# A change to a kernel

A Trainium2 kernel in Tile. Each change is traced through the code before it is run; then its result is given, and at the end why.

## The inputs

From the reference program:

~~~python
kernel_name = 'mk_decoder_preln_d2_seqx_r8_a07fb5'
~~~

The reference program's inputs, by name, type and shape:

~~~text
x: float32 [1, 1024, 128]
ctx_768: float32 [1, 6404, 96]
L0_attn_w_q: float32 [128, 128]
L0_attn_w_k: float32 [128, 128]
L0_attn_w_v: float32 [128, 128]
L0_attn_w_o: float32 [128, 128]
L0_xattn_wq: float32 [128, 128]
L0_xattn_bq: float32 [128]
L0_xattn_wk: float32 [96, 128]
L0_xattn_bk: float32 [128]
L0_xattn_wv: float32 [96, 128]
L0_xattn_bv: float32 [128]
L0_xattn_wo: float32 [128, 128]
L0_xattn_bo: float32 [128]
L0_ffn_rw1: float32 [128, 512]
L0_ffn_rb1: float32 [512]
L0_ffn_rw2: float32 [512, 8]
L0_ffn_rb2: float32 [8]
L0_ffn_W1: float32 [8, 128, 512]
L0_ffn_b1: float32 [8, 512]
L0_ffn_W2: float32 [8, 512, 128]
L0_ffn_b2: float32 [8, 128]
L1_attn_Wq: float32 [128, 128]
L1_attn_bq: float32 [128]
L1_attn_Wdown: float32 [128, 32]
L1_attn_bdown: float32 [32]
L1_attn_Wup: float32 [32, 256]
L1_attn_bup: float32 [256]
L1_attn_Wout: float32 [128, 128]
L1_attn_bout: float32 [128]
L1_xattn_w_q: float32 [128, 1024]
L1_xattn_w_kv: float32 [96, 2048]
L1_xattn_w_out: float32 [1024, 128]
L1_xattn_b_out: float32 [128]
L1_ffn_Wg: float32 [128, 8]
L1_ffn_bg: float32 [8]
L1_ffn_W1: float32 [8, 128, 512]
L1_ffn_W2: float32 [8, 512, 128]
L1_ffn_W3: float32 [8, 128, 512]
~~~

## The kernel

This version passes the check below. Parts that the changes do not touch are left out, as marked.

~~~python
from collections import deque
from contextlib import ExitStack
import numpy as np
import concourse.bass as bass
import concourse.tile as tile
from concourse import mybir
from concourse.masks import make_identity
FP = mybir.dt.float32
FPR = mybir.dt.float32r
BF = mybir.dt.bfloat16
I32 = mybir.dt.int32
AF = mybir.ActivationFunctionType
ALU = mybir.AluOpType
AX = mybir.AxisListType
PSUM = bass.MemoryType.PSUM
DRAM = bass.MemoryType.DRAM
T = 1024
TH = 512
E = 128
H = 16
HP = 8
DH = 8
SK = 6404
NKT = 51
CTX = 96
NE = 8
FF = 512
NC = FF // 128
EPS = 1e-5
D_LO = 1e-26
D_HI = 1e30
VW = 168
NFLAG = 32
ISQ8 = float(1.0 / np.sqrt(np.float32(8.0)))
NEG = -3.0e38
def ktile(j, s):
    return min(128, s - 128 * j)
class Task:
    def __init__(self, gen):
        self.gen, self.done = gen, False
    def step(self):
        if not self.done:
            try:
                next(self.gen)
            except StopIteration:
                self.done = True
    def finish(self):
        while not self.done:
            self.step()
class Decoder:
    def __init__(self, tc, io, out, exact_max, flags=None):
        self.tc, self.nc, self.io, self.out = tc, tc.nc, io, out
        self.exact = exact_max
        self.flags = flags
        self.nflag = 0
        self.pre = "g_" if exact_max else "f_"
        self.tasks = deque()
    def pool(self, ctx, name, bufs=1, **kw):
        if "space" not in kw:
            kw["reuse_waits"] = "tile"
        return ctx.enter_context(self.tc.tile_pool(name=self.pre + name, bufs=bufs, **kw))
    def mm(self, out, lhsT, rhs, start=True, stop=True, **kw):
        self.nc.tensor.matmul(out=out, lhsT=lhsT, rhs=rhs, start=start, stop=stop, **kw)
    def sc(self, name="sc"):
        return self.ps.tile([128, 2, 512], FP, name=name, tag="sc")
    def bank(self, name="acc"):
        return self.pa.tile([128, 512], FP, name=name, tag="acc")
    def wk(self, i, name, dtype=FP):
        return self.wkp.tile([128, TH], dtype, name=name, tag=f"s{i}")
    def spawn(self, gen):
        t = Task(gen)
        self.tasks.append(t)
        return t
    def tick(self, n=1):
        for _ in range(n):
            while self.tasks and self.tasks[0].done:
                self.tasks.popleft()
            if self.tasks:
                self.tasks[0].step()
    def need(self, *tasks):
        for t in tasks:
            t.finish()
    def run(self):
        with ExitStack() as ctx:
            self.setup(ctx)
            with ExitStack() as cr:
                with ExitStack() as cb:
                    self.open_l0(cb)
                    with ExitStack() as cq:
                        self.open_a0(cq)
                        pre = [Task(self.a0_pre(h)) for h in range(2)]
                        kv0 = [Task(self.k0_steps()), Task(self.v0_steps())]
                        pre[0].step()
                        self.init_l0()
                        self.need(pre[0])
                        self.load_ops(self.a0, 0, TH, 0)
                        self.need(pre[1])
                        self.load_ops(self.a0, 0, TH, 4)
                        self.tasks.extend(kv0)
                        self.attend8(0, TH, True, self.a0, tick=1, lag=2,
                                     ahead=lambda: self.load_ops(self.a0, 1, T, 0))
                        self.need(kv0[0])
                        pre = Task(self.chain(self.tail8(0, self.a0), self.x0_pre(0)))
# ... lines 104 to 135 left out
    def chain(self, *gens):
        for g in gens:
            yield from g
    def pause(self, n):
        for _ in range(n):
            yield
    def store(self, h):
        self.nc.sync.dma_start(
            out=self.out.rearrange("o (t p) d -> p (o t) d", p=128)[:, 4 * h:4 * h + 4, :], in_=self.x[h])
    def setup(self, ctx):
# ... lines 146 to 150 left out
        self.wkp = self.pool(ctx, "wk", bufs=1)
# ... lines 152 to 154 left out
        self.xT = [None, None]
        self.xn = [None, None]
        xin = self.io["x"].rearrange("o (t p) d -> p (o t) d", p=128)
        for h in range(2):
            self.x[h] = self.xp.tile([128, 4, E], FP, name="x", tag=f"x{h}")
            (nc.sync if h == 0 else nc.scalar).dma_start(out=self.x[h], in_=xin[:, 4 * h:4 * h + 4, :])
        self.ident = c.tile([128, 128], FP, name="ident")
        make_identity(nc, self.ident)
        self.ones = c.tile([128, 128], FP, name="ones")
        nc.vector.memset(self.ones, 1.0)
        self.onesb = c.tile([128, 128], BF, name="onesb")
        nc.vector.memset(self.onesb, 1.0)
        self.mhalf = c.tile([128, 4], FP, name="mhalf")
        nc.vector.memset(self.mhalf, -0.5)
        self.half = c.tile([128, 1], FP, name="half")
        nc.vector.memset(self.half, 0.5)
        bf = c.tile([128, H, DH], FP, name="blkf")
# ... lines 172 to 176 left out
        self.blk = c.tile([128, 128], BF, name="blk")
        nc.vector.tensor_copy(self.blk, bf.rearrange("p h d -> p (h d)"))
        self.half2 = c.tile([128, 32], BF, name="half2")
# ... lines 180 to 182 left out
    def new_flag(self):
        f = self.flags[:, self.nflag:self.nflag + 1]
        self.nflag += 1
        return f
    def bcast_row(self, pool, ap, n, name):
        t = pool.tile([128, n], FP, name=name)
        self.nc.sync.dma_start(out=t, in_=ap.rearrange("(o d) -> o d", o=1).broadcast_to([128, n]))
        return t
    def load(self, pool, name, shape, eng=None):
        t = pool.tile(shape, FP, name=name)
        (eng or self.nc.sync).dma_start(out=t, in_=self.io[name])
        return t
    def norm_steps(self, h):
        nc = self.nc
        x = self.x[h]
        st = self.lnp.tile([128, 4, 6], FP, name="ln_st", tag=f"st{h}")
        mv = self.lnp.tile([128, 4, 2], FP, name="ln_mv", tag=f"mv{h}")
        ve = self.lnp.tile([128, 4], FP, name="ln_ve", tag=f"ve{h}")
        rs = self.lnp.tile([128, 4], FP, name="ln_rs", tag=f"rs{h}")
        xn = self.lnp.tile([128, 4, E], FP, name="ln_xn", tag=f"xn{h}")
        xT = self.lnp.tile([128, TH], FP, name="ln_xT", tag=f"xT{h}")
        for t in range(4):
            nc.vector.bn_stats(out=st[:, t, :], in_=x[:, t, :])
        for t in range(4):
            nc.vector.bn_aggr(out=mv[:, t, :], in_=st[:, t, :])
        nc.gpsimd.tensor_scalar(ve, mv[:, :, 1], EPS, None, ALU.add)
        nc.gpsimd.tensor_tensor(rs, ve, self.mhalf, ALU.pow)
        yield
        for t in range(4):
            nc.vector.tensor_scalar(xn[:, t, :], x[:, t, :], mv[:, t, 0:1], rs[:, t:t + 1],
                                    ALU.subtract, ALU.mult)
        yield
        tp = self.sc("tp")
        for t in range(4):
            nc.tensor.transpose(tp[:, 0, 128 * t:128 * t + 128], xn[:, t, :], self.ident)
        nc.vector.tensor_copy(xT, tp[:, 0, :])
        self.xn[h], self.xT[h] = xn, xT
        yield
    def split3(self, dst, src, tmp):
        nc = self.nc
        nc.vector.tensor_copy(dst[:, 0, :], src)
        nc.vector.tensor_tensor(tmp, src, dst[:, 0, :], ALU.subtract)
        nc.vector.tensor_copy(dst[:, 1, :], tmp)
        nc.vector.tensor_tensor(dst[:, 2, :], tmp, dst[:, 1, :], ALU.subtract)
    def write_q(self, aug, q4):
        dma = self.nc.sync.dma_start
        dma(out=aug[:, 0:3, :], in_=q4[:, 0:3, :])
        dma(out=aug[:, 3:5, :], in_=q4[:, 0:2, :])
        dma(out=aug[:, 5:7, :], in_=q4[:, 0:4:3, :])
    def write_k(self, aug, k4, eng=None):
        dma = (eng or self.nc.sync).dma_start
        n = k4.shape[-1]
        dma(out=aug[:, 0:3, :], in_=k4[:, 0:1, :].broadcast_to([128, 3, n]))
        dma(out=aug[:, 3:5, :], in_=k4[:, 1:2, :].broadcast_to([128, 2, n]))
        dma(out=aug[:, 5:7, :], in_=k4[:, 2:4, :])
    def head_norms(self, src, n, dst):
        sq = self.wkp.tile([128, TH], BF, name="sq", tag="sq")
        self.nc.gpsimd.tensor_tensor(sq[:, 0:n], src, src, ALU.mult)
        t = self.sc("nm")
        self.mm(t[:, 0, 0:n], self.blk, sq[:, 0:n])
        self.nc.vector.tensor_reduce(dst, t[:, 0, 0:n], AX.X, ALU.max)
        return t[:, 0, 0:n]
    def shift_row(self, q2, qmx, kmx, dst):
        nc = self.nc
        s = [self.wkp.tile([128, 1], FP, name=f"sh{i}") for i in range(5)]
        nc.vector.tensor_scalar(s[0], qmx, 1e-30, None, ALU.max)
        nc.vector.tensor_tensor(s[1], kmx, s[0], ALU.mult)
        nc.vector.reciprocal(s[2], s[0])
        nc.vector.tensor_tensor(s[2], kmx, s[2], ALU.mult)
        nc.gpsimd.tensor_tensor(s[3], s[1], self.half, ALU.pow)
        nc.gpsimd.tensor_tensor(s[4], s[2], self.half, ALU.pow)
        nc.vector.tensor_scalar(s[3], s[3], -0.0625, None, ALU.mult)
        nc.vector.tensor_scalar(s[4], s[4], -0.0625, None, ALU.mult)
        nc.vector.tensor_scalar(dst, q2, s[4], s[3], ALU.mult, ALU.add)
    def q_steps(self, L, h, qT, kmx):
        nc = self.nc
        q4 = self.wkp.tile([128, 4, TH], BF, name="q4", tag="q4")
        tmp = self.wk(6, "tmp")
        self.split3(q4, qT, tmp)
        yield
        if self.exact:
            nc.vector.memset(q4[:, 3, :], 0.0)
        else:
            mq = self.wkp.tile([128, 1], FP, name="mq", tag="mq")
            q2 = self.head_norms(qT, TH, mq)
            yield
            self.shift_row(q2, mq, kmx, q4[:, 3, :])
        self.write_q(L["qa"][h], q4)
        yield
    def open_l0(self, ctx):
        nc, io = self.nc, self.io
        sp = self.pool(ctx, "l0")
        kp = self.pool(ctx, "l0_k")
        t2 = self.pool(ctx, "l0_t2", bufs=2)
        dp = self.pool(ctx, "l0_d", space=DRAM)
        self.ctxT = kp.tile([CTX + 1, SK], FP, name="ctxT")
        n = 4
        w = SK // n
        for i in range(n):
            (nc.gpsimd if i % 2 else nc.sync).dma_start(out=self.ctxT[:, i * w:(i + 1) * w],
                                                        in_=io["ctxT"][:, i * w:(i + 1) * w])
        Kt = [kp.tile([128, SK], BF, name=f"kt{i}") for i in range(2)]
        Qt = [kp.tile([128, 2, TH], BF, name=f"qt{i}") for i in range(2)]
        c = dict(t2=t2, K=Kt, sp=sp, loads=0)
        self.a0 = dict(c, name="a0", ops={}, batch=4)
        self.x0 = dict(c, name="x0", ops={}, batch=1, Q=Qt)
        for L, s in ((self.a0, T), (self.x0, SK)):
            L["ka"] = dp.tile([128, 7, s], BF, name=L["name"] + "_ka")
            L["qa"] = [dp.tile([128, 7, TH], BF, name=f"{L['name']}_qa{h}") for h in range(2)]
            L["od"] = [dp.tile([HP, 4, 32, TH], FP, name=f"{L['name']}_od{h}") for h in range(2)]
        if self.exact:
            self.gp = self.pool(ctx, "l0_g")
            self.gd = self.pool(ctx, "l0_gd", bufs=2, space=DRAM)
        w = self.load(sp, "a0_w", [128, 4, E], nc.scalar)
        self.kvw = self.load(sp, "x0_wkv", [CTX + 1, 2, E], nc.scalar)
        self.a0["w"], self.a0["wo"] = w, w[:, 3, :]
        self.a0["bo"] = None
        x0w = self.load(sp, "x0_w", [128, 2, E])
        self.x0["wq"], self.x0["wo"] = x0w[:, 0, :], x0w[:, 1, :]
        self.x0["bq"] = self.load(sp, "x0_bq", [128, 1])
        self.x0["bo"] = self.bcast_row(sp, io["x0_bo"], E, "x0_bo")
        self.a0["mx"] = [sp.tile([128, 2], FP, name=f"a0_mx{h}") for h in range(2)]
        self.x0["kmax"] = sp.tile([128, 16], FP, name="x0_kmax")
        self.a0["V"] = [sp.tile([128, 4, VW], FP, name=f"va{h}") for h in range(2)]
        self.V0 = sp.tile([128, NKT, VW], FP, name="V0")
    def open_a0(self, ctx):
        qp = self.pool(ctx, "a0_q")
        self.a0["Q"] = [qp.tile([128, 4, 2, TH], BF, name=f"qb{i}") for i in range(2)]
    def init_l0(self):
        nc = self.nc
        for i in range(2):
            nc.vector.memset(self.a0["Q"][i], 0.0)
            for b in (32, 96):
                nc.gpsimd.memset(self.a0["K"][i][b:b + 32, :], 0.0)
        for h in range(2):
            nc.gpsimd.memset(self.a0["V"][h], 1.0)
        for i in range(2):
            nc.gpsimd.memset(self.x0["Q"][i], 0.0)
        nc.gpsimd.memset(self.V0, 1.0)
    def v_view(self, V):
        return V[:, :, 0:144].rearrange("p t (h n) -> p t h n", n=9)[:, :, :, 0:8]
    def a0_pre(self, h):
        nc, L = self.nc, self.a0
        yield from self.norm_steps(h)
        xT, w = self.xT[h], L["w"]
        pj = self.sc("pj")
        for i in (1, 0):
            self.mm(pj[:, i, :], w[:, i, :], xT)
        c4 = L["t2"].tile([128, 2, 4, TH], BF, name="k4", tag="k4")
        r = L["t2"].tile([128, 2, TH], FP, name="kr", tag="kr", bufs=1)
        nc.scalar.copy(c4[:, :, 0, :], pj)
        nc.vector.tensor_tensor(r, pj, c4[:, :, 0, :], ALU.subtract)
        if not self.exact:
            sq = L["t2"].tile([128, 2, TH], BF, name="ksq", tag="ksq", bufs=1)
            nc.scalar.activation(sq, pj, AF.Square)
        yield
        nc.gpsimd.memset(c4[:, 1, 3, :], 1.0)
        nc.vector.tensor_copy(c4[:, :, 1, :], r)
        nc.vector.tensor_tensor(c4[:, :, 2, :], r, c4[:, :, 1, :], ALU.subtract)
        self.write_k(L["ka"][:, :, TH * h:TH * h + TH], c4[:, 1], nc.gpsimd)
        yield
        if self.exact:
            nc.vector.memset(c4[:, 0, 3, :], 0.0)
        else:
            nm = self.sc("nm")
            for i in (1, 0):
                self.mm(nm[:, i, :], self.blk, sq[:, i, :])
            mx = L["mx"][h]
            nc.vector.tensor_reduce(mx, nm, AX.X, ALU.max)
            if h:
                nc.vector.tensor_tensor(mx[:, 1:2], L["mx"][0][:, 1:2], mx[:, 1:2], ALU.max)
            self.shift_row(nm[:, 0, :], mx[:, 0:1], mx[:, 1:2], c4[:, 0, 3, :])
        self.write_q(L["qa"][h], c4[:, 0])
        yield
        pv = self.sc("pv")
        for t in range(4):
            self.mm(pv[:, 0, 128 * t:128 * t + 128], xT[:, 128 * t:128 * t + 128], w[:, 2, :])
        nc.scalar.copy(self.v_view(L["V"][h]), pv[:, 0, :].rearrange("p (t h d) -> p t h d", t=4, d=DH))
        yield
    def k0_steps(self):
        nc, L = self.nc, self.x0
        w = self.kvw
        nch = (SK + T - 1) // T
        for c in range(nch):
            n = min(T, SK - T * c)
            sl = slice(T * c, T * c + n)
            pj = self.sc("pk").rearrange("p a b -> p (a b)")
            for q in range(0, n, 512):
                e = min(n, q + 512)
                self.mm(pj[:, q:e], w[:, 0, :], self.ctxT[:, T * c + q:T * c + e])
            k4 = L["t2"].tile([128, 4, T], BF, name="k4", tag="k4")
            r = L["t2"].tile([128, T], FP, name="kr", tag="kr", bufs=1)
            nc.scalar.copy(k4[:, 0, 0:n], pj[:, 0:n])
            nc.gpsimd.memset(k4[:, 3, 0:n], 1.0)
            yield
            nc.vector.tensor_tensor(r[:, 0:n], pj[:, 0:n], k4[:, 0, 0:n], ALU.subtract)
            if not self.exact:
                sq = L["t2"].tile([128, T], BF, name="ksq", tag="ksq", bufs=1)
                nc.gpsimd.tensor_tensor(sq[:, 0:n], k4[:, 0, 0:n], k4[:, 0, 0:n], ALU.mult)
            yield
            nc.vector.tensor_copy(k4[:, 1, 0:n], r[:, 0:n])
            nc.vector.tensor_tensor(k4[:, 2, 0:n], r[:, 0:n], k4[:, 1, 0:n], ALU.subtract)
            self.write_k(L["ka"][:, :, sl], k4[:, :, 0:n])
            yield
            if not self.exact:
                t = self.sc("nm").rearrange("p a b -> p (a b)")
                for q in range(0, n, 512):
                    e = min(n, q + 512)
                    self.mm(t[:, q:e], self.blk, sq[:, q:e])
                nc.vector.tensor_reduce(L["kmax"][:, c:c + 1], t[:, 0:n], AX.X, ALU.max)
        if not self.exact:
            km = L["sp"].tile([128, 1], FP, name="x0_km")
            nc.vector.tensor_reduce(km, L["kmax"][:, 0:nch], AX.X, ALU.max)
            L["km"] = km
    def v0_steps(self):
        nc, w = self.nc, self.kvw
        vv = self.v_view(self.V0)
        for j0 in range(0, NKT, 4):
            pv = self.sc("pv")
            js = range(j0, min(j0 + 4, NKT))
            for j in js:
                kw = ktile(j, SK)
                self.mm(pv[0:kw, 0, 128 * (j - j0):128 * (j - j0) + 128], self.ctxT[:, 128 * j:128 * j + kw],
                        w[:, 1, :])
            full = sum(ktile(j, SK) == 128 for j in js)
            pr = pv[:, 0, :].rearrange("p (t h d) -> p t h d", t=4, d=DH)
            eng = nc.vector.tensor_copy if (j0 // 4) % 2 else nc.scalar.copy
            if full:
                eng(vv[:, j0:j0 + full], pr[:, 0:full])
            if full < len(js):
                kw = ktile(js[-1], SK)
                eng(vv[0:kw, js[-1]], pr[0:kw, full])
            yield
    def x0_pre(self, h):
        nc, L = self.nc, self.x0
        yield from self.norm_steps(h)
        pj = self.sc("pj")
        self.mm(pj[:, 0, :], L["wq"], self.xT[h])
        qT = self.wk(4, "qT")
        nc.vector.tensor_scalar(qT, pj[:, 0, :], L["bq"], None, ALU.add)
        yield
        yield from self.q_steps(L, h, qT, L.get("km"))
    def load_ops(self, L, h, s, p):
        if (h, p) in L["ops"]:
            return L["ops"][(h, p)]
        dma = self.nc.sync.dma_start
        kr = L["ka"].rearrange("p g n -> (p g) n")
        qr = L["qa"][h].rearrange("p g n -> (p g) n")
        i = L["loads"] % 2
        L["loads"] += 1
        Kt, Qt = L["K"][i], L["Q"][i]
        n = L["batch"]
        for hh in range(2):
            b = slice(64 * hh, 64 * hh + 56)
            if n == 1:
                r = slice(56 * (2 * p + hh), 56 * (2 * p + hh) + 56)
                dma(out=Qt[b, hh, :], in_=qr[r, :])
                dma(out=Kt[b, 0:s], in_=kr[r, 0:s])
            else:
                r = slice(112 * p, 112 * (p + n))
                q4 = qr[r, :].rearrange("(a c r) n -> c r a n", c=2, r=56)[hh]
                k4 = kr[r, 0:s].rearrange("(a c r) n -> c r a n", c=2, r=56)[hh]
                dma(out=Qt[b, :, hh, :], in_=q4)
                dma(out=Kt[b, 0:n * s].rearrange("r (a n) -> r a n", a=n), in_=k4)
        for k in range(n):
            L["ops"][(h, p + k)] = (Kt[:, k * s:(k + 1) * s], Qt if n == 1 else Qt[:, k])
        return L["ops"][(h, p)]
    def attend8(self, h, s, causal, L, tick=1, lag=1, ahead=None):
        nc = self.nc
        nk = (s + 127) // 128
        if L["name"] == "x0":
            Vt = lambda j: (self.V0, j)
        else:
            Vt = lambda j: (L["V"][j // 4], j % 4)
        groups = [(p, [j for j in (j0, j0 + 1) if j < nk]) for p in range(HP) for j0 in range(0, nk, 2)]
        npg = (nk + 1) // 2
        lastj = [max(j for j in range(nk) if j % 2 == r) for r in range(2)]
        accs, P = {}, {}
        def fetch(p):
            if p < HP:
                return self.load_ops(L, h, s, p)
            if ahead is not None:
                ahead()
        def offset(j):
            return max(0, 128 * j - TH * h) if causal else 0
        def scores(i):
# ... lines 469 to 472 left out
            for j in js:
# ... lines 474 to 477 left out
                t = P[(i, j)] = self.pp.tile([128, 2, TH], FP, name="P", tag="P")
# ... lines 479 to 486 left out
        def pv(i):
# ... lines 488 to 491 left out
            for hh in range(2):
                for j in js:
                    kw = ktile(j, s)
                    off = offset(j) if j >= 2 else 0
                    g = 32 * (2 * hh + j % 2)
                    c = 9 * (2 * p + hh)
                    V, jj = Vt(j)
                    self.mm(a[g:g + 32, off:TH], V[0:kw, jj, c:c + 32], P[(i, j)][0:kw, hh, off:TH],
# ... lines 500 to 502 left out
            if i % npg == npg - 1:
                ae = L["t2"].tile([128, TH], FP, name="ae", tag="ae")
# ... lines 505 to 515 left out
    def tail8(self, h, L):
# ... lines 517 to 537 left out
        xn = self.xp.tile([128, 4, E], FP, name="x", tag=f"x{h}")
# ... lines 539 to 543 left out
    def check_den(self, den, lo, hi):
        if self.exact:
            return
        nc = self.nc
        a, b = self.wk(6, "ck_a"), self.wk(7, "ck_b")
        nc.gpsimd.tensor_scalar(a, den, lo, None, ALU.is_ge)
        nc.gpsimd.tensor_scalar(b, den, hi, None, ALU.is_le)
        nc.gpsimd.tensor_tensor(a, a, b, ALU.mult)
        nc.vector.tensor_reduce(self.new_flag(), a, AX.X, ALU.min)
    def max_rows8(self, h, s, causal, Kt, Qt):
        nc = self.nc
        for hh in range(2):
            b = 64 * hh
            m = self.gp.tile([128, 4], FP, name="mx")
            for t in range(4):
                lim = TH * h + 128 * (t + 1) if causal else s
                nch = (lim + 1023) // 1024
                mc = self.gp.tile([128, 8], FP, name="mc")
                for c in range(nch):
                    w = min(1024, lim - 1024 * c)
                    sc = self.sc().rearrange("p a b -> p (a b)")
                    for q in range(0, w, 512):
                        ww = min(512, w - q)
                        self.mm(sc[:, q:q + ww], Qt[b:b + 56, hh, 128 * t:128 * t + 128],
                                Kt[b:b + 56, 1024 * c + q:1024 * c + q + ww])
                    src = sc
                    if causal:
                        src = self.gp.tile([128, 1024], FP, name="msb")
                        nc.scalar.copy(src[:, 0:w], sc[:, 0:w])
                        nc.gpsimd.affine_select(out=src[:, w - 128:w], in_=src[:, w - 128:w], pattern=[[-1, 128]],
                                                compare_op=ALU.is_ge, fill=NEG, base=0, channel_multiplier=1)
                    nc.vector.tensor_reduce(mc[:, c:c + 1], src[:, 0:w], AX.X, ALU.max)
                nc.vector.tensor_reduce(m[:, t:t + 1], mc[:, 0:nch], AX.X, ALU.max)
            self.neg_rows(self.gp, self.gd, m, [Qt[b + 7 * i + 6:b + 7 * i + 7, hh, :] for i in range(3)])
    def neg_rows(self, pool, dpool, m, dst):
        nc = self.nc
        nm = pool.tile([128, 4], FP, name="nm_a")
        tmp = pool.tile([128, 4], FP, name="nm_t")
        s3 = pool.tile([128, 3, 4], BF, name="nm_b")
        f3 = pool.tile([128, 3, 4], FP, name="nm_f")
        nc.vector.tensor_scalar(nm, m, -1.0, None, ALU.mult)
        self.split3(s3, nm, tmp)
        nc.vector.tensor_copy(f3, s3)
        tp = self.sc("nmp")
        nc.tensor.transpose(tp[0:12, 0, 0:128], f3.rearrange("p a b -> p (a b)"), self.ident)
        tb = pool.tile([12, 128], BF, name="nm_o")
        nc.vector.tensor_copy(tb, tp[0:12, 0, 0:128])
        d = dpool.tile([12, 128], BF, name="nm_d")
        nc.sync.dma_start(out=d, in_=tb)
        for i in range(3):
            nc.sync.dma_start(out=dst[i], in_=d[4 * i:4 * i + 4, :].rearrange("(o b) n -> o (b n)", o=1))
    def gates(self, pool, lg, bias, tri):
        nc = self.nc
        sh = [128, 4, NE, NE]
        s3 = [128, 4, NE]
        s = pool.tile(s3, FP, name="g_s")
        nc.vector.tensor_tensor(s, lg, bias.unsqueeze(1).broadcast_to(s3), ALU.add)
        gt = pool.tile(sh, FP, name="g_gt")
        ge = pool.tile(sh, FP, name="g_ge")
# ... lines 603 to 608 left out
        rk = pool.tile(s3, FP, name="g_rk")
        nc.vector.tensor_reduce(rk, gt, AX.X, ALU.add)
        m = pool.tile([128, 4], FP, name="g_m")
        nc.vector.tensor_reduce(m, s, AX.X, ALU.max)
        d = pool.tile(s3, FP, name="g_d")
        nc.vector.tensor_tensor(d, s, m.unsqueeze(2).broadcast_to(s3), ALU.subtract)
        ex = pool.tile(s3, FP, name="g_e")
        nc.scalar.activation(ex, d, AF.Exp)
        nc.vector.scalar_tensor_tensor(ex, rk, 1.5, ex, ALU.is_lt, ALU.mult)
        dn = pool.tile([128, 4], FP, name="g_dn")
        nc.vector.tensor_reduce(dn, ex, AX.X, ALU.add)
        rd = pool.tile([128, 4], FP, name="g_rd")
        nc.vector.reciprocal(rd, dn)
        g = pool.tile(s3, FP, name="gate")
        nc.vector.tensor_tensor(g, ex, rd.unsqueeze(2).broadcast_to(s3), ALU.mult)
        return g
    def tri_mask(self, pool):
        nc = self.nc
        t = pool.tile([128, NE, NE], FP, name="tri")
        nc.gpsimd.memset(t, 1.0)
        nc.gpsimd.affine_select(out=t, in_=t, pattern=[[1, NE], [-1, NE]], compare_op=ALU.is_gt, fill=0.0,
                                base=0, channel_multiplier=0)
        return t
    def gate_T(self, pool, g):
        gp = self.sc("gT")
        for t in range(4):
            self.nc.tensor.transpose(gp[0:NE, 0, 128 * t:128 * t + 128], g[:, t, :], self.ident)
        gT = pool.tile([NE, TH], FP, name="gateT")
        self.nc.vector.tensor_copy(gT, gp[0:NE, 0, :])
        return gT
    def open_ffn0(self, ctx):
        io = self.io
        kw = dict(side="right")
        wp = self.pool(ctx, "f0_w", **kw)
        F = self.f0 = dict(we=self.pool(ctx, "f0_we", bufs=3, **kw), e={})
# ... lines 644 to 651 left out
    def open_ffn0_rest(self, ctx):
        F = self.f0
        F["hp"] = self.pool(ctx, "f0_h", bufs=2, side="right")
        F["tp"] = self.pool(ctx, "f0_t", side="right")
    def expert0(self, hf, e):
        F = self.f0
        if e >= NE:
            hf, e = hf + 1, e - NE
        if hf < 2 and (hf, e) not in F["e"]:
            t = F["e"][(hf, e)] = F["we"].tile([128, 2, FF], FP, name="we", tag="we")
            self.nc.sync.dma_start(out=t[:, 0, :], in_=self.io["f0_W1"][e])
            self.nc.sync.dma_start(out=t[:, 1, :].rearrange("p (c d) -> p c d", d=E),
                                   in_=self.io["f0_W2"][e].rearrange("(c p) d -> p c d", p=128))
        return F["e"].get((hf, e))
    def ffn0(self, hf, rate):
        nc, F = self.nc, self.f0
        xT, bb, tp = self.xT[hf], F["bb"], F["tp"]
        def hidden(w, bcol):
            h = F["hp"].tile([128, NC, TH], FP, name="h", tag="h")
            for c in range(0, NC, 2):
                pj = self.sc("h")
                for i in range(2):
                    self.mm(pj[:, i, :], w[:, 128 * (c + i):128 * (c + i) + 128], xT)
                for i in range(2):
                    b = bb[:, bcol + c + i:bcol + c + i + 1]
                    nc.scalar.activation(h[:, c + i, :], pj[:, i, :], AF.Relu, bias=b)
                self.tick(rate)
            return h
# ... lines 680 to 686 left out
        xn = self.xp.tile([128, 4, E], FP, name="x", tag=f"x{hf}")
        ys = {}
        def expert(e):
            h = hs.pop(e)
            y = self.bank("y").rearrange("p (t d) -> p t d", d=E)
            w2 = self.expert0(hf, e)[:, 1, :].rearrange("p (c d) -> p c d", d=E)
            for t in range(4):
                for c in range(NC):
                    self.mm(y[:, t, :], h[:, c, 128 * t:128 * t + 128], w2[:, c, :],
                            start=c == 0, stop=c == NC - 1)
            ys[e] = y
        def add(e):
            y = ys.pop(e)
            for t in range(4):
                nc.vector.scalar_tensor_tensor(xn[:, t, :], y[:, t, :], g[:, t, e:e + 1], xn[:, t, :],
                                               ALU.mult, ALU.add)
# ... lines 703 to 719 left out
    def open_attn1(self, ctx):
        io = self.io
        wp = self.pool(ctx, "a1_w")
        A = self.a1 = dict(wp=wp)
        A["tp"] = self.pool(ctx, "a1_t", bufs=1)
        A["bp"] = self.pool(ctx, "a1_b", bufs=1)
        A["lp"] = self.pool(ctx, "a1_l")
        for nme, shp in (("a1_wq", [128, 256]), ("a1_bq", [1, 256]), ("a1_wd", [128, 32]), ("a1_wu", [33, 384]),
                         ("a1_bd", [32, 1]), ("a1_rope", [128, 8, 2, DH]), ("a1_wo", [128, E])):
            A[nme] = self.load(wp, nme, shp)
        A["bo"] = self.bcast_row(wp, io["a1_bo"], E, "a1_bo")
    def attn1(self, hf):
# ... lines 732 to 734 left out
        xT = self.xT[hf]
        base = A["lp"].tile([128, 4, E], FP, name="xb")
        nc.gpsimd.tensor_tensor(base, self.x[hf], A["bo"].unsqueeze(1).broadcast_to([128, 4, E]), ALU.add)
        lat = A["lp"].tile([33, TH], FP, name="lat")
        nc.gpsimd.memset(lat[32:33, :], 1.0)
        pj = self.sc("pj")
        self.mm(pj[0:32, 0, :], A["a1_wd"], xT)
        nc.vector.tensor_scalar(lat[0:32, :], pj[0:32, 0, :], A["a1_bd"], None, ALU.add)
        xn = self.xp.tile([128, 4, E], FP, name="x", tag=f"x{hf}")
# ... lines 744 to 746 left out
        for t in range(4):
# ... lines 748 to 752 left out
            rt = tp.tile([128, 2, 2, E], FP, name="rt")
# ... lines 754 to 758 left out
            v = tp.tile([128, E], FP, name="v")
            nc.scalar.copy(v, pj[:, 1, 256:384])
            qk = tp.tile([128, 2, H, DH], FP, name="qk")
            nc.vector.tensor_tensor(qk.rearrange("p i h d -> p i (h d)"), rt[:, :, 0, :], rt[:, :, 1, :], ALU.add)
            yield
            s = tp.tile([128, H, H], FP, name="s")
            for i in range(2):
                hs = slice(8 * i, 8 * i + 8)
                pr = bp.tile(hg, FP, name="pr", tag="pr")
# ... lines 768 to 771 left out
            m = tp.tile([128, H], FP, name="m")
            nc.vector.tensor_reduce(m, s, AX.X, ALU.max)
            nc.vector.tensor_tensor(s, s, m.unsqueeze(2).broadcast_to([128, H, H]), ALU.subtract)
            e = tp.tile([128, H, H], FP, name="e")
            nc.scalar.activation(e, s, AF.Exp, scale=ISQ8)
            yield
            dn = tp.tile([128, H], FP, name="dn")
            nc.vector.tensor_reduce(dn, e, AX.X, ALU.add)
            rd = tp.tile([128, H], FP, name="rd")
            nc.vector.reciprocal(rd, dn)
            yield
            o = tp.tile([128, H, DH], FP, name="o")
            for i in range(2):
                hs = slice(8 * i, 8 * i + 8)
                pv = bp.tile(hd, FP, name="pv", tag="pv")
# ... lines 787 to 795 left out
            oT = tp.tile([128, 128], FP, name="oT")
# ... lines 797 to 803 left out
    def open_x1(self, ctx):
        X = self.x1 = {}
        kw = dict(side="right")
# ... lines 807 to 816 left out
    def xattn1(self, ctx, ca, other):
        nc, io, X = self.nc, self.io, self.x1
        sp, kp, vp, wp, cp, sm = (X[k] for k in ("sp", "kp", "vp", "wp", "cp", "sm"))
        NCH = (SK + 511) // 512
        den = [sp.tile([128, 2, TH], FP, name=f"den{i}") for i in range(2)]
        W, C, K, V, Q, bias, sqs, nk, acc, P, qn = {}, {}, {}, {}, {}, {}, {}, {}, {}, {}, {}
        xacc = [None, None]
        def base(hf):
            xacc[hf] = self.xp.tile([128, 4, E], FP, name="x", tag=f"x{hf}")
            nc.gpsimd.tensor_tensor(xacc[hf], self.x[hf], X["bo"].unsqueeze(1).broadcast_to([128, 4, E]), ALU.add)
        def weights(p):
            t = W[p] = wp.tile([128, 4, 128], FP, name="w", tag="w")
            nc.sync.dma_start(out=t, in_=io["x1_w"][p])
            if not self.exact:
                nk[p] = sm.tile([128, 4], FP, name="nk", tag="nk")
                nc.vector.memset(nk[p], 0.0)
        def ctx_chunk(p, c, tag):
            c %= NCH
            w = min(512, SK - 512 * c)
            t = C[(c, tag)] = cp.tile([CTX, 512], FP, name="cc", tag=tag)
            nc.sync.dma_start(out=t[:, 0:w], in_=io["ctxT"][0:CTX, 512 * c:512 * c + w])
        def key_chunk(p, c):
# ... lines 839 to 844 left out
            kt = K[(p, c)] = kp.tile([128, 2, 512], FPR, name="kt", tag="kt")
# ... lines 846 to 852 left out
            sq = sm.tile([128, 512], BF, name="sq", tag=f"sq{c % 4}", bufs=1)
# ... lines 854 to 862 left out
        def value_chunk(p, c):
# ... lines 864 to 867 left out
            vt = V[(p, c)] = vp.tile([128, 4, 128], FP, name="vt", tag="vt")
# ... lines 869 to 877 left out
        def query(p, hh, hf):
# ... lines 879 to 882 left out
            hi = qp.tile([128, TH], FPR, name="qhi", tag=f"hi{hh}{hf}")
            lo = qp.tile([128, TH], FPR, name="qlo", tag=f"lo{hh}{hf}")
# ... lines 885 to 889 left out
            if hh == 0:
                qn[(p, hf)] = sm.tile([128, TH], BF, name="qsq", tag=f"qsq{hf}", bufs=1)
            a = slice(64 * hh, 64 * hh + 64)
            nc.scalar.activation(qn[(p, hf)][a, :], pq[a, :], AF.Square)
        def bound(p, hfs):
            b = sm.tile([128, 2], FP, name="bias", tag=f"bias{hfs[0]}")
# ... lines 896 to 904 left out
            n2 = sm.tile([128, 2], FP, name="n2", tag="n2")
# ... lines 906 to 911 left out
            mx = sm.tile([1, 2, 32], FP, name="mx", tag="mx")
            nc.vector.tensor_reduce(mx, tp.rearrange("o a (g r) -> o a r g", g=4), AX.X, ALU.max)
            pr = sm.tile([1, 2], FP, name="pr", tag="pr")
# ... lines 915 to 920 left out
        def max_pass(p, hf):
            for hh in range(2):
                t3 = sh[(hh, hf)] = sm.tile([3, TH], BF, name="shr", tag=f"shr{hh}{hf}", bufs=1)
                hi, lo = Q[(p, hh, hf)]
                m = sm.tile([128, 4], FP, name="xm", tag="xm")
                for t in range(4):
                    mc = sm.tile([128, 16], FP, name="xmc", tag="xmc")
# ... lines 928 to 936 left out
        def scores(p, j, hfs):
# ... lines 938 to 942 left out
            for hh in range(2):
# ... lines 944 to 950 left out
                t = P[(p, j, hfs, hh)] = self.pp.tile([128, 2, TH], FP, name="P", tag="P")
                s = slice(hfs[0], hfs[-1] + 1)
                nc.scalar.activation(t[0:kw, s], sc[0:kw, s], AF.Exp, scale=0.125,
                                     bias=bias[(p, hfs[0])][0:kw, hh:hh + 1])
        def pv(p, j, hfs):
            c, i = j // 4, j % 4
            kw = ktile(j, SK)
# ... lines 958 to 997 left out
        for hh in range(2):
# ... lines 999 to 1041 left out
    def open_ffn1(self, ctx):
        nc, io = self.nc, self.io
        wp = self.pool(ctx, "f1_w")
        F = self.f1 = dict(we=self.pool(ctx, "f1_we", bufs=2), e={})
# ... lines 1046 to 1048 left out
        oneh = F["oneh"] = wp.tile([NE, NE, 128], FP, name="oneh")
# ... lines 1050 to 1052 left out
        zb = F["zb"] = wp.tile([1, 512], BF, name="zb")
# ... lines 1054 to 1056 left out
    def open_ffn1_rest(self, ctx):
        F = self.f1
        kw = dict(side="right")
        F["hp"] = self.pool(ctx, "f1_h", bufs=2, **kw)
        F["tp"] = self.pool(ctx, "f1_t", bufs=2, **kw)
    def expert1(self, hf, e):
        F = self.f1
        if e >= NE:
            hf, e = hf + 1, e - NE
        if hf < 2 and (hf, e) not in F["e"]:
            t = F["e"][(hf, e)] = F["we"].tile([128, 3, FF], FP, name="we", tag="we")
            self.nc.sync.dma_start(out=t[:, 0, :], in_=self.io["f1_W1"][e])
            self.nc.sync.dma_start(out=t[:, 1, :], in_=self.io["f1_W3"][e])
            self.nc.sync.dma_start(out=t[:, 2, :].rearrange("p (c d) -> p c d", d=E),
                                   in_=self.io["f1_W2"][e].rearrange("(c p) d -> p c d", p=128))
        return F["e"].get((hf, e))
    def ffn1(self, hf):
        nc, F = self.nc, self.f1
        xT, xtok, tp = self.xT[hf], self.xn[hf], F["tp"]
        base = tp.tile([128, 4, E], FP, name="xb")
# ... lines 1077 to 1085 left out
        def hidden(e):
# ... lines 1087 to 1089 left out
            xs = tp.tile([128, TH], FP, name="xs", tag="xs")
            nc.vector.tensor_tensor(xs, xT, wb, ALU.mult)
            h = F["hp"].tile([128, NC, TH], FP, name="h", tag="h")
            for c in range(NC):
# ... lines 1094 to 1096 left out
                sg = tp.tile([128, TH], FP, name="sg", tag="sg")
# ... lines 1098 to 1111 left out
        xn = self.xp.tile([128, 4, E], FP, name="x", tag=f"x{hf}")
# ... lines 1113 to 1159 left out
def rope_tables():
    inv = np.float32(1.0) / np.float32(10000.0) ** (np.arange(0, DH, 2, dtype=np.float32) / np.float32(DH))
    fr = (np.arange(T, dtype=np.float32)[:, None] * inv[None]).astype(np.float32)
    co, si = np.cos(fr), np.sin(fr)
    one = np.concatenate([co, co, -si, si], axis=1).reshape(8, 128, 2, DH).transpose(1, 0, 2, 3)
    return np.ascontiguousarray(one.astype(np.float32))
def decoder_kernel(tc, io, out):
    nc = tc.nc
    with ExitStack() as ctx:
        fp = ctx.enter_context(tc.tile_pool(name="flags", bufs=1))
        flags = fp.tile([128, NFLAG], FP, name="flags")
        nc.vector.memset(flags, 1.0)
        Decoder(tc, io, out, False, flags).run()
        with tc.tile_pool(name="flag_ps", bufs=1, space=PSUM) as pp:
            mn = fp.tile([128, 1], FP, name="mn")
            nc.vector.tensor_reduce(mn, flags, AX.X, ALU.min)
            bad = fp.tile([128, 1], FP, name="bad")
            nc.vector.tensor_scalar(bad, mn, -1.0, 1.0, ALU.mult, ALU.add)
            one = fp.tile([128, 1], FP, name="one")
            nc.vector.memset(one, 1.0)
            t = pp.tile([1, 1], FP, name="t")
            nc.tensor.matmul(out=t, lhsT=bad, rhs=one, start=True, stop=True)
            cnt = fp.tile([1, 1], I32, name="cnt")
# ... lines 1183 to 1186 left out
def kernel(**inputs):
# ... lines 1188 to 1191 left out
    io = {n: nc.dram_tensor(f"in_{n}", a.shape, mybir.dt.from_np(a.dtype), kind="ExternalInput").ap()
          for n, a in arrays.items()}
    arrays = {f"in_{n}": a for n, a in arrays.items()}
    out = nc.dram_tensor("out_0", (1, T, E), FP, kind="ExternalOutput").ap()
# ... lines 1196 to 1200 left out
~~~

## The check

Each version is built for the chip and then run in the instruction-level simulator with its race detector on. The run must end, and the outputs must be finite and agree with the reference within bounds. A version can fail by a data race, a semaphore race, a deadlock, NaN or inf, wrong values, a read of memory that it has not written, or a refusal by the build. The simulator fills memory that was never written with NaN and refuses most reads of bytes that still belong to an earlier tile. Tile gives a tile its slot at its first write; tiles of one tag take their slots in the order in which the code first writes them, while other ready work may be reordered; a deadlock over slots is found when the kernel is built.

## Change 1, to the kernel above

~~~diff
--- before.py
+++ after.py
@@ -29,7 +29,7 @@
 EPS = 1e-5
 D_LO = 1e-26
 D_HI = 1e30
-VW = 168
+VW = 9 * H
 NFLAG = 32
 ISQ8 = float(1.0 / np.sqrt(np.float32(8.0)))
 NEG = -3.0e38
@@ -94,6 +94,8 @@
                         self.init_l0()
                         self.need(pre[0])
                         self.load_ops(self.a0, 0, TH, 0)
+                        for _ in range(8):
+                            kv0[0].step()
                         self.need(pre[1])
                         self.load_ops(self.a0, 0, TH, 4)
                         self.tasks.extend(kv0)
@@ -220,21 +222,20 @@
         yield
     def split3(self, dst, src, tmp):
         nc = self.nc
-        nc.vector.tensor_copy(dst[:, 0, :], src)
-        nc.vector.tensor_tensor(tmp, src, dst[:, 0, :], ALU.subtract)
-        nc.vector.tensor_copy(dst[:, 1, :], tmp)
-        nc.vector.tensor_tensor(dst[:, 2, :], tmp, dst[:, 1, :], ALU.subtract)
-    def write_q(self, aug, q4):
+        nc.vector.tensor_copy(dst[0], src)
+        nc.vector.tensor_tensor(tmp, src, dst[0], ALU.subtract)
+        nc.vector.tensor_copy(dst[1], tmp)
+        nc.vector.tensor_tensor(dst[2], tmp, dst[1], ALU.subtract)
+    def write_q(self, aug, q6):
         dma = self.nc.sync.dma_start
-        dma(out=aug[:, 0:3, :], in_=q4[:, 0:3, :])
-        dma(out=aug[:, 3:5, :], in_=q4[:, 0:2, :])
-        dma(out=aug[:, 5:7, :], in_=q4[:, 0:4:3, :])
+        dma(out=aug[:, 0:6, :], in_=q6)
+        dma(out=aug[:, 6:8, :], in_=q6[:, 0:2, :])
     def write_k(self, aug, k4, eng=None):
         dma = (eng or self.nc.sync).dma_start
         n = k4.shape[-1]
         dma(out=aug[:, 0:3, :], in_=k4[:, 0:1, :].broadcast_to([128, 3, n]))
-        dma(out=aug[:, 3:5, :], in_=k4[:, 1:2, :].broadcast_to([128, 2, n]))
-        dma(out=aug[:, 5:7, :], in_=k4[:, 2:4, :])
+        dma(out=aug[:, 3:6, :], in_=k4[:, 1:4, :])
+        dma(out=aug[:, 6:8, :], in_=k4[:, 3:4, :].broadcast_to([128, 2, n]))
     def head_norms(self, src, n, dst):
         sq = self.wkp.tile([128, TH], BF, name="sq", tag="sq")
         self.nc.gpsimd.tensor_tensor(sq[:, 0:n], src, src, ALU.mult)
@@ -256,18 +257,20 @@
         nc.vector.tensor_scalar(dst, q2, s[4], s[3], ALU.mult, ALU.add)
     def q_steps(self, L, h, qT, kmx):
         nc = self.nc
-        q4 = self.wkp.tile([128, 4, TH], BF, name="q4", tag="q4")
+        q6 = self.wkp.tile([128, 6, TH], BF, name="q6", tag="q6")
         tmp = self.wk(6, "tmp")
-        self.split3(q4, qT, tmp)
+        self.split3([q6[:, i, :] for i in range(3)], qT, tmp)
+        nc.gpsimd.tensor_copy(q6[:, 3, :], q6[:, 0, :])
+        nc.gpsimd.memset(q6[:, 5, :], 0.0)
         yield
         if self.exact:
-            nc.vector.memset(q4[:, 3, :], 0.0)
+            nc.vector.memset(q6[:, 4, :], 0.0)
         else:
             mq = self.wkp.tile([128, 1], FP, name="mq", tag="mq")
             q2 = self.head_norms(qT, TH, mq)
             yield
-            self.shift_row(q2, mq, kmx, q4[:, 3, :])
-        self.write_q(L["qa"][h], q4)
+            self.shift_row(q2, mq, kmx, q6[:, 4, :])
+        self.write_q(L["qa"][h], q6)
         yield
     def open_l0(self, ctx):
         nc, io = self.nc, self.io
@@ -287,8 +290,8 @@
         self.a0 = dict(c, name="a0", ops={}, batch=4)
         self.x0 = dict(c, name="x0", ops={}, batch=1, Q=Qt)
         for L, s in ((self.a0, T), (self.x0, SK)):
-            L["ka"] = dp.tile([128, 7, s], BF, name=L["name"] + "_ka")
-            L["qa"] = [dp.tile([128, 7, TH], BF, name=f"{L['name']}_qa{h}") for h in range(2)]
+            L["ka"] = dp.tile([128, 8, s], BF, name=L["name"] + "_ka")
+            L["qa"] = [dp.tile([128, 8, TH], BF, name=f"{L['name']}_qa{h}") for h in range(2)]
             L["od"] = [dp.tile([HP, 4, 32, TH], FP, name=f"{L['name']}_od{h}") for h in range(2)]
         if self.exact:
             self.gp = self.pool(ctx, "l0_g")
@@ -303,61 +306,66 @@
         self.x0["bo"] = self.bcast_row(sp, io["x0_bo"], E, "x0_bo")
         self.a0["mx"] = [sp.tile([128, 2], FP, name=f"a0_mx{h}") for h in range(2)]
         self.x0["kmax"] = sp.tile([128, 16], FP, name="x0_kmax")
-        self.a0["V"] = [sp.tile([128, 4, VW], FP, name=f"va{h}") for h in range(2)]
-        self.V0 = sp.tile([128, NKT, VW], FP, name="V0")
+        self.a0["V"] = [sp.tile([128, 4 * VW + 24], FP, name=f"va{h}") for h in range(2)]
+        self.V0 = sp.tile([128, NKT * VW + 24], FP, name="V0")
     def open_a0(self, ctx):
         qp = self.pool(ctx, "a0_q")
         self.a0["Q"] = [qp.tile([128, 4, 2, TH], BF, name=f"qb{i}") for i in range(2)]
     def init_l0(self):
         nc = self.nc
-        for i in range(2):
-            nc.vector.memset(self.a0["Q"][i], 0.0)
-            for b in (32, 96):
-                nc.gpsimd.memset(self.a0["K"][i][b:b + 32, :], 0.0)
-        for h in range(2):
-            nc.gpsimd.memset(self.a0["V"][h], 1.0)
-        for i in range(2):
-            nc.gpsimd.memset(self.x0["Q"][i], 0.0)
-        nc.gpsimd.memset(self.V0, 1.0)
+        for n, Q in ((0, self.a0["Q"][0]), (1, self.a0["Q"][1]), (2, self.x0["Q"][0]), (3, self.x0["Q"][1])):
+            Q = Q if n < 2 else Q.unsqueeze(1)
+            eng = nc.vector if n < 2 else nc.gpsimd
+            eng.memset(Q[64:128, :, 0, :], 0.0)
+            eng.memset(Q[0:64, :, 1, :], 0.0)
+        for V in (*self.a0["V"], self.V0):
+            n = V.shape[-1] - 24
+            nc.gpsimd.memset(self.v_view(V)[:, :, :, DH:DH + 1], 1.0)
+            nc.gpsimd.memset(V[:, n:n + 24], 0.0)
     def v_view(self, V):
-        return V[:, :, 0:144].rearrange("p t (h n) -> p t h n", n=9)[:, :, :, 0:8]
+        n = V.shape[-1] - 24
+        return V[:, 0:n].rearrange("p (t h n) -> p t h n", h=H, n=DH + 1)
     def a0_pre(self, h):
         nc, L = self.nc, self.a0
         yield from self.norm_steps(h)
         xT, w = self.xT[h], L["w"]
         pj = self.sc("pj")
-        for i in (1, 0):
-            self.mm(pj[:, i, :], w[:, i, :], xT)
-        c4 = L["t2"].tile([128, 2, 4, TH], BF, name="k4", tag="k4")
+        for i in range(2):
+            self.mm(pj[:, i, :], w[:, 1 - i, :], xT)
+        c10 = L["t2"].tile([128, 10, TH], BF, name="k4", tag="k4")
         r = L["t2"].tile([128, 2, TH], FP, name="kr", tag="kr", bufs=1)
-        nc.scalar.copy(c4[:, :, 0, :], pj)
-        nc.vector.tensor_tensor(r, pj, c4[:, :, 0, :], ALU.subtract)
+        k, q = c10[:, 0:4, :], c10[:, 4:10, :]
+        p1, p2, p3 = c10[:, 0:5:4, :], c10[:, 3:6:2, :], c10[:, 1:7:5, :]
+        nc.scalar.copy(p1, pj)
+        nc.vector.tensor_tensor(r, pj, p1, ALU.subtract)
         if not self.exact:
             sq = L["t2"].tile([128, 2, TH], BF, name="ksq", tag="ksq", bufs=1)
             nc.scalar.activation(sq, pj, AF.Square)
         yield
-        nc.gpsimd.memset(c4[:, 1, 3, :], 1.0)
-        nc.vector.tensor_copy(c4[:, :, 1, :], r)
-        nc.vector.tensor_tensor(c4[:, :, 2, :], r, c4[:, :, 1, :], ALU.subtract)
-        self.write_k(L["ka"][:, :, TH * h:TH * h + TH], c4[:, 1], nc.gpsimd)
+        nc.gpsimd.memset(k[:, 2, :], 1.0)
+        nc.gpsimd.memset(q[:, 5, :], 0.0)
+        nc.scalar.copy(q[:, 3, :], pj[:, 1, :])
+        nc.vector.tensor_copy(p2, r)
+        nc.vector.tensor_tensor(p3, r, p2, ALU.subtract)
+        self.write_k(L["ka"][:, :, TH * h:TH * h + TH], k, nc.gpsimd)
         yield
         if self.exact:
-            nc.vector.memset(c4[:, 0, 3, :], 0.0)
+            nc.vector.memset(q[:, 4, :], 0.0)
         else:
             nm = self.sc("nm")
-            for i in (1, 0):
+            for i in range(2):
                 self.mm(nm[:, i, :], self.blk, sq[:, i, :])
             mx = L["mx"][h]
             nc.vector.tensor_reduce(mx, nm, AX.X, ALU.max)
             if h:
-                nc.vector.tensor_tensor(mx[:, 1:2], L["mx"][0][:, 1:2], mx[:, 1:2], ALU.max)
-            self.shift_row(nm[:, 0, :], mx[:, 0:1], mx[:, 1:2], c4[:, 0, 3, :])
-        self.write_q(L["qa"][h], c4[:, 0])
+                nc.vector.tensor_tensor(mx[:, 0:1], L["mx"][0][:, 0:1], mx[:, 0:1], ALU.max)
+            self.shift_row(nm[:, 1, :], mx[:, 1:2], mx[:, 0:1], q[:, 4, :])
+        self.write_q(L["qa"][h], q)
         yield
         pv = self.sc("pv")
         for t in range(4):
             self.mm(pv[:, 0, 128 * t:128 * t + 128], xT[:, 128 * t:128 * t + 128], w[:, 2, :])
-        nc.scalar.copy(self.v_view(L["V"][h]), pv[:, 0, :].rearrange("p (t h d) -> p t h d", t=4, d=DH))
+        nc.scalar.copy(self.v_view(L["V"][h])[:, :, :, 0:DH], pv[:, 0, :].rearrange("p (t h d) -> p t h d", t=4, d=DH))
         yield
     def k0_steps(self):
         nc, L = self.nc, self.x0
@@ -373,15 +381,15 @@
             k4 = L["t2"].tile([128, 4, T], BF, name="k4", tag="k4")
             r = L["t2"].tile([128, T], FP, name="kr", tag="kr", bufs=1)
             nc.scalar.copy(k4[:, 0, 0:n], pj[:, 0:n])
-            nc.gpsimd.memset(k4[:, 3, 0:n], 1.0)
+            nc.gpsimd.memset(k4[:, 2, 0:n], 1.0)
             yield
             nc.vector.tensor_tensor(r[:, 0:n], pj[:, 0:n], k4[:, 0, 0:n], ALU.subtract)
             if not self.exact:
                 sq = L["t2"].tile([128, T], BF, name="ksq", tag="ksq", bufs=1)
                 nc.gpsimd.tensor_tensor(sq[:, 0:n], k4[:, 0, 0:n], k4[:, 0, 0:n], ALU.mult)
             yield
-            nc.vector.tensor_copy(k4[:, 1, 0:n], r[:, 0:n])
-            nc.vector.tensor_tensor(k4[:, 2, 0:n], r[:, 0:n], k4[:, 1, 0:n], ALU.subtract)
+            nc.vector.tensor_copy(k4[:, 3, 0:n], r[:, 0:n])
+            nc.vector.tensor_tensor(k4[:, 1, 0:n], r[:, 0:n], k4[:, 3, 0:n], ALU.subtract)
             self.write_k(L["ka"][:, :, sl], k4[:, :, 0:n])
             yield
             if not self.exact:
@@ -390,13 +398,14 @@
                     e = min(n, q + 512)
                     self.mm(t[:, q:e], self.blk, sq[:, q:e])
                 nc.vector.tensor_reduce(L["kmax"][:, c:c + 1], t[:, 0:n], AX.X, ALU.max)
+            yield
         if not self.exact:
             km = L["sp"].tile([128, 1], FP, name="x0_km")
             nc.vector.tensor_reduce(km, L["kmax"][:, 0:nch], AX.X, ALU.max)
             L["km"] = km
     def v0_steps(self):
         nc, w = self.nc, self.kvw
-        vv = self.v_view(self.V0)
+        vv = self.v_view(self.V0)[:, :, :, 0:DH]
         for j0 in range(0, NKT, 4):
             pv = self.sc("pv")
             js = range(j0, min(j0 + 4, NKT))
@@ -433,17 +442,18 @@
         Kt, Qt = L["K"][i], L["Q"][i]
         n = L["batch"]
         for hh in range(2):
-            b = slice(64 * hh, 64 * hh + 56)
+            b = slice(64 * hh, 64 * hh + 64)
             if n == 1:
-                r = slice(56 * (2 * p + hh), 56 * (2 * p + hh) + 56)
+                r = slice(64 * (2 * p + hh), 64 * (2 * p + hh) + 64)
                 dma(out=Qt[b, hh, :], in_=qr[r, :])
-                dma(out=Kt[b, 0:s], in_=kr[r, 0:s])
             else:
-                r = slice(112 * p, 112 * (p + n))
-                q4 = qr[r, :].rearrange("(a c r) n -> c r a n", c=2, r=56)[hh]
-                k4 = kr[r, 0:s].rearrange("(a c r) n -> c r a n", c=2, r=56)[hh]
+                q4 = qr[128 * p:128 * (p + n), :].rearrange("(a c r) n -> c r a n", c=2, r=64)[hh]
                 dma(out=Qt[b, :, hh, :], in_=q4)
-                dma(out=Kt[b, 0:n * s].rearrange("r (a n) -> r a n", a=n), in_=k4)
+        if n == 1:
+            dma(out=Kt[:, 0:s], in_=kr[128 * p:128 * p + 128, 0:s])
+        else:
+            dma(out=Kt[:, 0:n * s].rearrange("r (a n) -> r a n", a=n),
+                in_=kr[128 * p:128 * (p + n), 0:s].rearrange("(a r) n -> r a n", r=128))
         for k in range(n):
             L["ops"][(h, p + k)] = (Kt[:, k * s:(k + 1) * s], Qt if n == 1 else Qt[:, k])
         return L["ops"][(h, p)]
@@ -451,9 +461,9 @@
         nc = self.nc
         nk = (s + 127) // 128
         if L["name"] == "x0":
-            Vt = lambda j: (self.V0, j)
+            Vt = lambda j: (self.V0, VW * j)
         else:
-            Vt = lambda j: (L["V"][j // 4], j % 4)
+            Vt = lambda j: (L["V"][j // 4], VW * (j % 4))
         groups = [(p, [j for j in (j0, j0 + 1) if j < nk]) for p in range(HP) for j0 in range(0, nk, 2)]
         npg = (nk + 1) // 2
         lastj = [max(j for j in range(nk) if j % 2 == r) for r in range(2)]
@@ -495,8 +505,8 @@
                     off = offset(j) if j >= 2 else 0
                     g = 32 * (2 * hh + j % 2)
                     c = 9 * (2 * p + hh)
-                    V, jj = Vt(j)
-                    self.mm(a[g:g + 32, off:TH], V[0:kw, jj, c:c + 32], P[(i, j)][0:kw, hh, off:TH],
+                    V, o = Vt(j)
+                    self.mm(a[g:g + 32, off:TH], V[0:kw, o + c:o + c + 32], P[(i, j)][0:kw, hh, off:TH],
                             start=j < 2, stop=j == lastj[j % 2])
             for j in js:
                 del P[(i, j)]
@@ -564,8 +574,8 @@
                     sc = self.sc().rearrange("p a b -> p (a b)")
                     for q in range(0, w, 512):
                         ww = min(512, w - q)
-                        self.mm(sc[:, q:q + ww], Qt[b:b + 56, hh, 128 * t:128 * t + 128],
-                                Kt[b:b + 56, 1024 * c + q:1024 * c + q + ww])
+                        self.mm(sc[:, q:q + ww], Qt[b:b + 64, hh, 128 * t:128 * t + 128],
+                                Kt[b:b + 64, 1024 * c + q:1024 * c + q + ww])
                     src = sc
                     if causal:
                         src = self.gp.tile([128, 1024], FP, name="msb")
@@ -574,7 +584,7 @@
                                                 compare_op=ALU.is_ge, fill=NEG, base=0, channel_multiplier=1)
                     nc.vector.tensor_reduce(mc[:, c:c + 1], src[:, 0:w], AX.X, ALU.max)
                 nc.vector.tensor_reduce(m[:, t:t + 1], mc[:, 0:nch], AX.X, ALU.max)
-            self.neg_rows(self.gp, self.gd, m, [Qt[b + 7 * i + 6:b + 7 * i + 7, hh, :] for i in range(3)])
+            self.neg_rows(self.gp, self.gd, m, [Qt[b + 8 * i + 4:b + 8 * i + 5, hh, :] for i in range(3)])
     def neg_rows(self, pool, dpool, m, dst):
         nc = self.nc
         nm = pool.tile([128, 4], FP, name="nm_a")
@@ -582,7 +592,7 @@
         s3 = pool.tile([128, 3, 4], BF, name="nm_b")
         f3 = pool.tile([128, 3, 4], FP, name="nm_f")
         nc.vector.tensor_scalar(nm, m, -1.0, None, ALU.mult)
-        self.split3(s3, nm, tmp)
+        self.split3([s3[:, i, :] for i in range(3)], nm, tmp)
         nc.vector.tensor_copy(f3, s3)
         tp = self.sc("nmp")
         nc.tensor.transpose(tp[0:12, 0, 0:128], f3.rearrange("p a b -> p (a b)"), self.ident)
~~~

### Trace

1. The hunks, in order.
 - `VW` goes from 168 to 9*16 = 144.
 - `run` gains eight `kv0[0].step()` calls before `self.need(pre[1])`.
 - `split3` takes a list of planes. `write_q` takes six planes and `write_k` a new plane order; both fill 8 rows in DRAM.
 - `q_steps`: tag `q6`, 6 planes.
 - `open_l0`: `ka`/`qa` get 8 rows; `va` becomes [128, 600] and `V0` [128, 7368].
 - `init_l0`: Q is zeroed by halves, K no longer; V gets ones only in column 8 of each head and zeros in the last 24 columns.
 - `v_view` becomes flat, 9 wide.
 - `a0_pre`: `c10` of 10 planes under tag `k4`, with q/k order swapped in PSUM.
 - `k0_steps`: planes 1, 2, 3 permuted, one more yield. `v0_steps` slices 0:DH.
 - `load_ops`: 64 rows per head, one K DMA. `attend8`: `Vt` returns a flat offset. `max_rows8`: 64 rows and row 8i+4. `neg_rows`: list argument.

2. Do the augmented rows still pair up? `write_q` gives [q6[0..5], q6[0], q6[1]], which with `q_steps` is [q1, q2, q3, q1, shift, 0, q1, q2]. `write_k` with k4 = [k1, k3, 1, k2] gives [k1, k1, k1, k3, 1, k2, k2, k2]. The products are q1k1, q2k1, q3k1, q1k3, shift, 0, q1k2, q2k2. The old seven were q1k1, q2k1, q3k1, q1k2, q2k2, q1k3, shift. The sets are equal, and 0*k2 is finite because `tensor_copy(k4[:, 3, 0:n], r[:, 0:n])` writes k2.

3. The planes in `a0_pre`. `c10[:, 0:5:4]` is planes 0 and 4; `3:6:2` is 3 and 5; `1:7:5` is 1 and 6. With k = 0..3 and q = 4..9, p1 hits k[0] and q[0], p2 hits k[3] and q[1], p3 hits k[1] and q[2]. k[2] (plane 2) is one, q[3] (7) is copied from `pj[:, 1, :]`, q[4] (8) is the shift and q[5] (9) zero. All ten are written. PSUM plane 0 is `w[:, 1, :]` (keys) and plane 1 is queries, matching p1's order. `q[:, 3, :]` rounds the same PSUM value to bf16 on ScalarE as p1 does. GpSimd does its memsets in SBUF here. Clean.

4. The maxima. `mx[:, 0:1]` is now the key maximum and is carried over h. `shift_row(nm[:, 1, :], mx[:, 1:2], mx[:, 0:1], ...)` passes q2, qmx, kmx in signature order. Clean.

5. The eight early key steps. Each chunk now yields 4 times, so eight steps finish chunks 0 and 1 (columns 0..2047). The last chunk, c = 6, has n = 6404 - 6144 = 260. `ctxT`, `kvw` and `blk` are issued in `open_l0` and `setup`, before. Tag `k4` has 2 slots: c10(h0), chunk 0, chunk 1, c10(h1) are each fully issued, DMA reads included, before the slot comes round again. `kr` and `ksq` have one slot and their readers are in the same chunk. No held tile waits for a later one. `km` is set after the final yield, and `self.need(kv0[0])` runs to the end.

6. `load_ops`. Head rows are 8 dims * 8 = 64, and pair p spans 128p..128p+127, with p = 7 ending at 1024 = 128*8. For n = 4 the K view `(a r) n -> r a n` gives 128 x 4 x s, at most 4096 columns of 6404. Q half hh goes to partitions 64hh..64hh+63 of plane hh. Could the other half be dirty? `eng.memset(Q[64:128, :, 0, :], 0.0)` and `eng.memset(Q[0:64, :, 1, :], 0.0)` cover exactly the complements, for the x0 tiles through `unsqueeze(1)` as well. K rows are all 128 loaded, so the dropped K zeroing is covered. The operands in `scores` are left out; the old zeroing of K rows 32..63 fits a 128-row contraction.

7. Exact path: the ones row of dim i is 8i+4, and `Qt[b + 8 * i + 4:...]` matches; q plane 4 was zeroed. Correct.

8. Space. Tag `k4` grows by 2*(10240-8192) = 4096 B and `q6` by 2048. `V0` shrinks from 34272 to 29472 (-4800) and the two `va` tiles by 288 each (-576). The net during l0 is +768 B, and +2048 B when l0 is closed. The total cannot be formed, since pools in `setup` and others are left out.

9. V reads. lhsT is `V[0:kw, o + c:o + c + 32]`, with c up to 135, so the top is o+167, past 144. For the last tile of a buffer it needs 23 columns, and the tail has 24 zeros: in bounds at 7200+167 = 7367 <= 7368. For a middle tile it spills into tile j+1. With j = 0 and c = 117 it reads columns 0..4 of tile 1, which `vv[:, j0:j0 + full]` wrote on all 128 rows. For `va`, t = 0..3 are all written by the `scalar.copy` in `a0_pre`.

10. Who writes tile 50 of `V0`? In `v0_steps` at j0 = 48, js = 48, 49, 50; `ktile(50, SK)` = 6404-6400 = 4, so full = 2. `eng(vv[:, 48:50], ...)` covers tiles 48 and 49, and `eng(vv[0:kw, js[-1]], pr[0:kw, full])` writes rows 0..3 only of tile 50. Rows 4..127 of its data columns 0..7 of each head used to come from `nc.gpsimd.memset(self.V0, 1.0)`, now removed. The new `memset(self.v_view(V)[:, :, :, DH:DH + 1], 1.0)` reaches only column 8 of each head, and the tail memset starts at 7344. Those rows stay unwritten.

11. Is that block ever read? j = 50 reads `V[0:4, ...]`: safe. j = 49 has kw = 128 and o = 7056. For p = 6, hh = 1: c = 117 and columns 7173..7204, where 7200..7204 are tile 50 columns 0..4 on rows 0..127. For p = 7: c = 126 reaches 14 columns and c = 135 reaches 23. Rows 4..127 there hold the NaN fill. Before, columns 144..167 belonged to the same tile and were ones. No schedule avoids this; no instruction writes the bytes.

12. Where the NaN goes. An lhsT column gives an output row, so for c = 117 rows g+27..g+31 of the accumulator bank become NaN, at all columns of TH. The wanted rows are g..g+8 and stay finite. The spare rows still sit in `a[g:g + 32, ...]`, in PSUM, and the `ae` tile [128, TH] and `od` [HP, 4, 32, TH] have room for all 32. Which rows the evacuation and `tail8` use is left out. NaN already arises in the matmul, in operand and result alike. The bytes were no earlier tile's in the printed order, so the fill shows up as NaN and not as a refusal over stale bytes.

13. Weighing. Row pairing, slots, bounds and Q zeroing hold. The certain fault is the read by the j = 49 matmul in x0 of the never-written rows 4..127 of tile 50, for heads 13 to 15. It should be met first as NaN on the way. The same cause could be reported as a read of unwritten memory; a pass is left only if NaN in spare rows is tolerated everywhere. A space refusal is possible but unsupported.

Verdict before the run: it produces NaN or inf (chance of passing: 13 in 100).

### Result

The version read memory that it had not written, or went out of bounds.

~~~text
RuntimeError: Attempt to read data for sbuf tensor V0_153 (id: 32) accessed memory that's partially uninitialized
~~~

## Trying a fix

Step 10 names the missing write and step 11 the read. The message's `V0_153` is the tile named `V0`; "partially uninitialized" fits the read of columns 7173 to 7204, whose columns of tile 49 are set while rows 4..127 of the data columns of tile 50 are not. `init_l0` must fill the last tile.

~~~diff
--- before.py
+++ after.py
@@ -321,6 +321,6 @@
         for V in (*self.a0["V"], self.V0):
             n = V.shape[-1] - 24
+            nc.gpsimd.memset(V[:, n - VW:n + 24], 0.0)
             nc.gpsimd.memset(self.v_view(V)[:, :, :, DH:DH + 1], 1.0)
-            nc.gpsimd.memset(V[:, n:n + 24], 0.0)
     def v_view(self, V):
         n = V.shape[-1] - 24
~~~

The zeros now cover columns 7200 to 7367 of `V0`, and the ones and the four value rows land afterwards. The reads of tile 49 for heads 13 to 15 then meet only written bytes. No tile grows. The remaining risk is in left-out lines: an x0 matmul that likely would have to run before `v0_steps` ends to fail, or a fault elsewhere that the message hid. Both weigh little. Chance of passing: 85 in 100.

The patched version passed the check.

The run confirms the cause: with tile 50's bytes written, the check passes; the patched version was not run on a chip. The patch cures the fault. It gives up no part of the change, though the value copies into the last tile of each buffer must now land after the wider memset, whose columns they share. For the two `va` tiles the wider memset is more than needed, since `a0_pre` writes all their data columns. The forecast's remark on an x0 matmul ahead of `v0_steps` rested on left-out lines, as its "likely" says.

## Why change 1 failed

The rule is the check's: no read of memory that the version has not written. `attend8` reads 32 columns from each head's start, whatever those columns mean, so every row of the operand must be written, also where only spare output rows use it. Before the change, the 168-column stride kept that read inside its own tile, and the full memset had written every row.

On a chip the leftover bytes enter only spare output rows, outside g..g+8. Whether `tail8` tolerates NaN or inf there is left out, so harm is unclear and not run.

The trace in hindsight. The forecast kind before the run was wrong: it expected NaN, and the run stopped on the uninitialized read. Steps 10 and 11 decided it, and their column ranges recount correctly. Step 11 is too wide only in "Rows 4..127 there hold the NaN fill": in the two reads for p = 7, column 7208, and in the last one also column 7217, is a ones column and is written. Step 12 is false in "NaN already arises in the matmul" and in "the fill shows up as NaN": the simulator refused the read. It was right that the refusal would not be one over stale bytes. Step 13 is false in "should be met first as NaN on the way", though it did name the report of unwritten memory as an alternative. The pass of the patched version settles the doubts on space, row pairing and early key steps for the simulator. Step 6 on `scores` and step 12 on `tail8` and the evacuation rested on left-out lines.

To carry over. When a change narrows a tile's stride below the end of the last fixed-width read from the tile's start and replaces a full memset by a partial one, check who writes the next tile's bytes on every row read, especially beside a ragged last tile.
